# A change to a kernel

A Trainium2 kernel in raw Bass. Each change is traced through the code before it is run; then its result is given, and at the end why.

## The inputs

From the reference program:

~~~python
kernel_name = 'mk_conv_attn_hybrid_d2_conv_nhwc768_r4_b21587'
~~~

The reference program's inputs, by name, type and shape:

~~~text
x: float32 [16, 16, 16, 192]
L0_conv_W1: float32 [48, 192]
L0_conv_b1: float32 [48]
L0_conv_W2: float32 [192, 48]
L0_conv_b2: float32 [192]
L1_attn_Wq: float32 [192, 192]
L1_attn_bq: float32 [192]
L1_attn_Wk: float32 [192, 16]
L1_attn_bk: float32 [16]
L1_attn_Wv: float32 [192, 16]
L1_attn_bv: float32 [16]
L1_ffn_gate_w: float32 [8, 192]
L1_ffn_gate_bank: float32 [8, 192, 384]
L1_ffn_up_bank: float32 [8, 192, 384]
L1_ffn_down_bank: float32 [8, 384, 192]
~~~

## The kernel

This version passes the check below. Parts that the changes do not touch are left out, as marked.

~~~python
import math
from contextlib import ExitStack
import concourse.bass as bass
from concourse import mybir
F32 = mybir.dt.float32
F32R = mybir.dt.float32r
I32 = mybir.dt.int32
ALU = mybir.AluOpType
ACT = mybir.ActivationFunctionType
AX = mybir.AxisListType
P = 128
IMAGES, SIDE, C = 16, 16, 192
SEQ = SIDE * SIDE
TOKENS = IMAGES * SEQ
DH = 48
DP = 64
# ... lines 17 to 23 stand in the diff
QUADS = TILES // QT
HT, HR = 2, 4
LAG = 3
LAG_OUT = LAG + 1
RING = 2
# ... lines 29 to 33 left out
TILES_USED = 2 * TOKENS // P + EXPERTS - 1
TILES_MAX = -(-TILES_USED // XR) * XR
GC = C + CB
ROW = GC + 8
# ... lines 38 to 43 stand in the diff
def turned(i, r):
    return i + r // RING, r % RING
def made(n):
    return n + 1 + RING
def freed(n):
    return n + 1
def bcast(ap, axis, n):
    v = ap.unsqueeze(axis)
    shape = list(v.shape)
    shape[axis] = n
    return v.broadcast_to(shape)
def program(nc, x, xT, w1, w2, lowpass, wqkv, cos, sin, gate, wgu, down, tri, ident, iotas, ytab, out):
    rows = nc.dram_tensor("rows", [TOKENS + P, ROW], F32)
    row_tiles = rows[0:TOKENS, :].rearrange("(t p) c -> p t c", p=P)
    with ExitStack() as whole:
# ... lines 59 to 74 left out
        wa_hi = keep("wa_hi", [P, EXPERTS, 2 * HID], F32R)
# ... lines 76 to 82 left out
        shift, rstd = keep("shift", [P, TILES]), keep("rstd", [P, TILES])
        lg = keep("lg", [P, TILES, EXPERTS])
# ... lines 85 to 97 stand in the diff
    def __init__(self, nc, stack, phase):
        self.nc, self.stack, self.phase = nc, stack, phase
    def sb(self, name, shape, dt=F32):
        return self.stack.enter_context(self.nc.sbuf_tensor(f"{self.phase}_{name}", shape, dt))
    def ps(self, name, shape):
        return self.stack.enter_context(self.nc.psum_tensor(f"{self.phase}_{name}", shape, F32))
# ... lines 104 to 110 stand in the diff
    with ExitStack() as stack:
        a = Scope(nc, stack, "front")
        w1a, w1b, w2s, lp, g, g_hi, g_lo, yt, yt_hl, lp_hi, lp_lo, w2_hi, w2_lo, xta, xtb = (v[:] for v in early)
        y_bias, half = a.sb("y_bias", [P, 1]), a.sb("half", [P, 1])
# ... lines 115 to 124 stand in the diff
        rec, wt = a.sb("rec", [P, RING, QT * HEADS]), a.sb("wt", [P, RING, QT * HEADS])
        stats, mv = a.sb("stats", [P, RING, QT, 6]), a.sb("mv", [P, RING, QT, 2])
        vtmp, minus = a.sb("vtmp", [P, RING, QT]), a.sb("minus", [P, RING, QT])
        zero = a.sb("zero", [P, ROW])
# ... lines 129 to 138 stand in the diff
        down_in = a.sem("down_in")
        sum_done, sum_out = a.sem("sum_done"), a.sem("sum_out")
# ... lines 141 to 145 left out
        hi_done, down_hi_done = a.sem("hi_done"), a.sem("down_hi_done")
        stored = a.sem("stored")
# ... lines 148 to 154 stand in the diff
        stats_done, mv_done = a.sem("stats_done"), a.sem("mv_done")
        eps_done, pow_done, mean_done, dev_done = (a.sem(n) for n in ("eps_done", "pow_done", "mean_done", "dev_done"))
        pool_turn, dve_turn = a.sem("pool_turn"), a.sem("dve_turn")
        early_chain = a.sem("early_chain")
        early_less, early_ex, early_chosen, early_gates = (a.sem(n) for n in ("early_less", "early_ex", "early_chosen", "early_gates"))
        xr_done, rtr_done, rev_done = a.sem("xr_done"), a.sem("rtr_done"), a.sem("rev_done")
# ... lines 161 to 163 left out
        with nc.Block() as block:
            @block.sync
            def _(sp):
                def load_turned(q):
                    at = bass.ts(q, QT * P)
                    sp.dma_start(xta[:, at], xT[0:P, at]).then_inc(xt_in[q], 16)
                    sp.dma_start(xtb[0:CB, at], xT[P:C, at]).then_inc(xt_in[q], 16)
                def load_rows(q):
                    sp.dma_start(xs[:, bass.ts(q, QT), :].rearrange("p t c -> p (t c)"),
                                 x[:, bass.ts(q, QT * XC)]).then_inc(x_in[q], 16)
                def load_weights(e):
                    sp.dma_start(w_lo[:, e].rearrange("p b h -> p (b h)").bitcast(F32), wgu[:, e, :]).then_inc(w_in[e], 16)
                sp.wait_ge(wide, 2)
# ... lines 177 to 188 stand in the diff
                sp.dma_start(wqb[0:CB, :], wqkv[P:C, :]).then_inc(wq_in, 16)
                sp.dma_start(wqb[CB + 1:CB + 2, :], wqkv[C:C + 1, :]).then_inc(wq_in, 16)
                load_rows(1)
# ... lines 192 to 207 stand in the diff
                    sp.dma_start(wd[:, e, 1, :].bitcast(F32), down[:, e, :]).then_inc(down_in, 16)
                for s in range(RING):
                    sp.sem_inc(rows_out[s], 32)
                for q in range(QUADS):
                    s = q % RING
                    sp.wait_ge(xr_done, made(q))
                    sp.dma_start(row_tiles[:, bass.ts(q, QT), 0:C], xr[:, s]).then_inc(rows_out[s], 16)
                    sp.dma_start(row_tiles[:, bass.ts(q, QT), C:GC], xr[:, s, :, P:C]).then_inc(rows_out[s], 16)
                    sp.wait_ge(res_done, made(q))
                    sp.dma_start(out_tiles[:, bass.ts(q, QT), :], xs[:, bass.ts(q, QT), 0:C]).then_inc(base_out[s], 16)
                sp.wait_ge(stored, 16)
                for s in range(RING):
                    sp.wait_ge(rows_out[s], 32 * (QUADS // RING + 1))
                    sp.wait_ge(base_out[s], 16 * (QUADS // RING))
            @block.tensor
            def _(pe):
                for c in (w1_done, fft_done, w2_done, tr_done, rtr_done, proj_done, lg_mm_done):
                    pe.sem_inc(c, RING)
                def in_product(q):
                    s = q % RING
                    pe.wait_ge(xt_in[q], 32)
                    pe.wait_ge(gelu_done, freed(q))
# ... lines 230 to 234 left out
                def lowpass_product(q):
                    s = q % RING
                    pe.wait_ge(g_lo_done, made(q))
                    pe.wait_ge(abs_done, freed(q))
                    for h in range(2):
                        hi, lo = (v[:, s, h].rearrange("p m d -> p (m d)") for v in (g_hi, g_lo))
                        nc.tensor.matmul(ps_f[:, s, 0:SEQ], hi, lp_hi[:, h, :], start=(h == 0), stop=False)
                        nc.tensor.matmul(ps_f[:, s, 0:SEQ], hi, lp_lo[:, h, :], start=False, stop=False)
                        ins = nc.tensor.matmul(ps_f[:, s, 0:SEQ], lo, lp_hi[:, h, :], start=False, stop=(h == 1))
                    ins.then_inc(fft_done, 1)
                def out_product(q):
                    s = q % RING
                    pe.wait_ge(yt_lo_done, made(q))
                    pe.wait_ge(added, freed(q))
                    for m in range(2):
                        for h in range(2):
                            at = ps_c[:, s, m, h * C:(h + 1) * C]
                            both = yt_hl[:, s, m, bass.ts(h, P)]
                            nc.tensor.matmul(at, both, w2_hi, start=True, stop=False)
                            ins = nc.tensor.matmul(at, both, w2_lo, start=False, stop=True)
# ... lines 255 to 264 stand in the diff
                    for t in range(QT):
                        nc.tensor.transpose(ps_a[:, bass.ts(t, P)], xs[:, QT * q + t, 0:P], eye[:])
                        ins = nc.tensor.transpose(ps_b[:, bass.ts(t, P)], xs[:, QT * q + t, P:XC], eye[:])
                    ins.then_inc(tr_done, 1)
                def project(q):
                    s = q % RING
# ... lines 271 to 285 stand in the diff
                        bank = ps_ra[:, bass.ts(k, P)] if k < 4 else ps_rb[:, bass.ts(k - 4, P)]
# ... lines 287 to 318 stand in the diff
                pe.wait_ge(added, made(last - 1))
# ... lines 320 to 334 stand in the diff
                    act.sem_inc(c, RING)
                def gelu(q):
                    s = q % RING
                    act.wait_ge(w1_done, made(q))
                    act.wait_ge(fft_done, freed(q))
                    act.wait_ge(g_lo_done, freed(q))
                    nc.scalar.activation(g[:, s].rearrange("p h m d -> p m h d")[:, :, :, 0:DH],
                                         ps_w1[:, s].rearrange("p (m h d) -> p m h d", m=2, h=2)[:, :, :, 0:DH],
                                         ACT.Gelu).then_inc(g_made, 1)
                    act.wait_ge(g_made, q + 1)
                    nc.scalar.activation(g_hi[:, s], g[:, s], ACT.Copy).then_inc(gelu_done, 1)
                def magnitude(q):
                    s = q % RING
                    act.wait_ge(fft_done, made(q))
                    act.wait_ge(w2_done, freed(q))
                    act.wait_ge(yt_lo_done, freed(q))
                    nc.scalar.activation(yt[:, s, :], ps_f[:, s, 0:SEQ], ACT.Abs, bias=y_bias[:, 0:1])
                    for m in range(2):
                        b = slice(DP * m, DP * (m + 1))
                        ins = nc.scalar.activation(yt_hl[b, s, m, :], ps_f[b, s, 0:SEQ], ACT.Abs, bias=y_bias[b, 0:1])
                    ins.then_inc(abs_done, 1)
                def split(e):
                    act.wait_ge(w_in[e], 16)
                    act.wait_ge(w1_done, made(e))
                    nc.scalar.activation(wa_hi[:, e, :], wa_lo[:, e, :].bitcast(F32), ACT.Copy)
                    nc.scalar.activation(wb_hi[:, e, :], wb_lo[:, e, :].bitcast(F32), ACT.Copy).then_inc(hi_done, 1)
                def split_down(e):
                    nc.scalar.activation(wd[:, e, 0, :], wd[:, e, 1, :].bitcast(F32), ACT.Copy).then_inc(down_hi_done, 1)
# ... lines 363 to 378 stand in the diff
                    act.wait_ge(diff_done, made(q))
                    nc.scalar.activation(ex[:, s], diff[:, s], ACT.Exp, scale=SCALE).then_inc(ex_done, 1)
# ... lines 381 to 392 stand in the diff
                    act.wait_ge(rtr_done, freed(q))
                    act.wait_ge(dev_done, made(q))
                    for t in range(QT):
                        at = QT * q + t
# ... lines 397 to 438 stand in the diff
                    if n == 2:
# ... lines 440 to 455 stand in the diff
                    pool.sem_inc(pool_turn, 1)
                    nc.gpsimd.tensor_scalar(vtmp[:, s, :], xs[:, at, C + 1], EPS, None, ALU.add).then_inc(in_eps, 1)
                    pool.wait_ge(in_eps, made(q))
                    pool.sem_inc(pool_turn, 1)
                    nc.gpsimd.tensor_tensor(rstd[:, at], vtmp[:, s, :], half[:, 0:1].broadcast_to([P, QT]),
# ... lines 461 to 463 left out
                    nc.gpsimd.tensor_tensor(xs[:, at, C + 1], vtmp[:, s, :], rstd[:, at], ALU.mult).then_inc(in_dev, 1)
                def split(e):
                    pool.wait_ge(hi_done, e + 1)
                    pool.sem_inc(pool_turn, 1)
                    nc.gpsimd.tensor_tensor(wa_lo[:, e, :], wa_lo[:, e, :].bitcast(F32), wa_hi[:, e, :].bitcast(F32), ALU.subtract)
                def split_down(e):
                    pool.wait_ge(down_hi_done, e + 1)
                    pool.sem_inc(pool_turn, 1)
                    low = wd[:, e, 1, :]
                    nc.gpsimd.tensor_tensor(low, low.bitcast(F32), wd[:, e, 0, :].bitcast(F32), ALU.subtract)
                def rotate_key(q):
                    s = q % RING
# ... lines 476 to 490 stand in the diff
                    pool.wait_ge(res_done, q + RING)
                    pool.sem_inc(pool_turn, 1)
                    w = wt[:, s].rearrange("p (t h) -> p t h", t=QT)
                    for h in range(2):
# ... lines 495 to 501 stand in the diff
                    pool.wait_ge(mv_done, made(q))
                    pool.sem_inc(pool_turn, 1)
                    nc.gpsimd.tensor_scalar(vtmp[:, s, :], mv[:, s, :, 1], EPS, None, ALU.add).then_inc(eps_done, 1)
                    nc.gpsimd.tensor_scalar(minus[:, s, :], mv[:, s, :, 0], -1.0, None, ALU.mult).then_inc(mean_done, 1)
                    pool.wait_ge(eps_done, made(q))
                    pool.sem_inc(pool_turn, 1)
                    nc.gpsimd.tensor_tensor(rstd[:, at], vtmp[:, s, :], half[:, 0:1].broadcast_to([P, QT]),
                                            ALU.pow).then_inc(pow_done, 1)
                    pool.wait_ge(pow_done, made(q))
                    pool.wait_ge(mean_done, made(q))
                    pool.sem_inc(pool_turn, 1)
# ... lines 513 to 539 stand in the diff
                def g_low(q):
                    s = q % RING
                    dve.wait_ge(gelu_done, made(q))
                    dve.wait_ge(fft_done, freed(q))
                    nc.vector.tensor_tensor(g_lo[:, s], g[:, s], g_hi[:, s].bitcast(F32),
                                            ALU.subtract).then_inc(g_lo_done, 1)
                def yt_low(q):
                    s = q % RING
                    dve.wait_ge(abs_done, made(q))
                    dve.wait_ge(w2_done, freed(q))
                    for m in range(2):
                        b, o = slice(DP * m, DP * (m + 1)), slice(DP * (1 - m), DP * (2 - m))
                        ins = nc.vector.tensor_tensor(yt_hl[o, s, m, :], yt[b, s], yt_hl[b, s, m, :].bitcast(F32),
                                                      ALU.subtract)
                    ins.then_inc(yt_lo_done, 1)
                def finish(q):
                    s = q % RING
                    dve.wait_ge(x_in[q], 16)
                    dve.wait_ge(w2_done, made(q))
                    for m in range(2):
                        at = xs[:, bass.ts(2 * q + m, 2), 0:C]
                        ins = nc.vector.tensor_tensor(
                            at, ps_c[:, s, m, 0:2 * C].rearrange("p (h c) -> p h c", h=2), at, ALU.add)
                    ins.then_inc(added, 1)
                    dve.wait_ge(added, made(q))
                    dve.sem_inc(dve_turn, 1)
                    for t in range(QT):
                        ins = nc.vector.bn_stats(stats[:, s, t, :], xs[:, QT * q + t, 0:C])
                    ins.then_inc(in_stats, 1)
                    dve.wait_ge(in_stats, made(q))
                    dve.sem_inc(dve_turn, 1)
                    for t in range(QT):
                        ins = nc.vector.bn_aggr(xs[:, QT * q + t, C:XC], stats[:, s, t, :])
                    ins.then_inc(in_mv, 1)
# ... lines 574 to 589 stand in the diff
                            out=prod[:, t], in0=ps_q[:, s, t // 2, (t % 2) * QW:(t % 2) * QW + C].rearrange("p (h d) -> p h d", h=HEADS),
                            scalar=rstd[:, bass.ds(QT * q + t, 1)], in1=bcast(kk[:, s, t, :], 1, HEADS), op0=ALU.mult, op1=ALU.mult)
                    ins.then_inc(prod_done, 1)
                    dve.wait_ge(prod_done, made(q))
                    nc.vector.tensor_reduce(score[:, s], prod[:].rearrange("p t h d -> p (t h) d"), AX.X,
                                            ALU.add).then_inc(score_done, 1)
                    dve.wait_ge(score_done, made(q))
                    nc.vector.tensor_tensor(diff[:, s], score[:, s], score[:, s], ALU.subtract).then_inc(diff_done, 1)
                def weights(q):
                    s = q % RING
                    dve.wait_ge(ex_done, made(q))
                    nc.vector.tensor_scalar(den[:, s], ex[:, s], float(HEADS), None, ALU.mult).then_inc(den_done, 1)
# ... lines 602 to 604 left out
                    dve.wait_ge(pv_done, freed(q))
                    nc.vector.tensor_tensor(wt[:, s], den[:, s], rec[:, s], ALU.mult).then_inc(wt_done, 1)
                def residual(q):
# ... lines 608 to 610 left out
                    nc.vector.tensor_tensor(at, at, pv[:], ALU.add).then_inc(res_done, 1)
# ... lines 612 to 617 left out
                    dve.wait_ge(pow_done, freed(q))
                    dve.wait_ge(mean_done, freed(q))
# ... lines 620 to 624 left out
                nc.vector.tensor_tensor(lp_lo, lp, lp_hi.bitcast(F32), ALU.subtract)
                nc.vector.tensor_tensor(w2_lo, w2s, w2_hi.bitcast(F32), ALU.subtract).then_inc(const_lo_done, 1)
# ... lines 627 to 633 stand in the diff
                yt_low(last)
                finish(last - 1)
                finish(last)
                split(0)
                for n in range(QUADS):
                    scores(n)
                    if n:
                        residual(n - 1)
# ... lines 642 to 650 stand in the diff
                    steps[0] += 1
                    dve.wait_ge(early_chain, steps[0])
                dve.wait_ge(desc_in, 16)
                dve.wait_ge(lg_done, made(EARLY // QT - 1))
                n = EARLY * EXPERTS
                free = prod[:].rearrange("p t h d -> p (t h d)")
                work = [free[:, k * n:k * n + n].rearrange("p (t e) -> p t e", e=EXPERTS) for k in range(2)]
                work.append(free[:, 2 * n:2 * n + 12 * EARLY].rearrange("p (k t) -> p k t", k=12))
                choose_experts(nc, dve, then, lg, choice, work, slice(0, EARLY), early_less, early_ex, early_chosen, early_gates)
def choose_experts(nc, dve, then, lg, choice, work, at, diff_done, ex_done, chosen, gates_done):
    pr, m1, m2, both, gates, desc = choice
    tmp, tmp2, red = work
    tt2, ts = nc.vector.tensor_tensor, nc.vector.tensor_scalar
# ... lines 664 to 669 left out
    tt2(lg[:, at], lg[:, at], over(mx), ALU.subtract).then_inc(diff_done, 1)
# ... lines 671 to 686 left out
    tt2(both[:, at], m1[:, at], m2[:, at], ALU.add).then_inc(chosen, 1)
# ... lines 688 to 694 left out
    tt2(gates[:, at], tmp[:], tmp2[:], ALU.add).then_inc(gates_done, 1)
def routing_phase(nc, lg, choice, tri, iotas, row_tiles, idx_map, tile_exp, switch, out, scattered):
    E, T = EXPERTS, TILES
    pr, m1, m2, both, gates, desc = choice
    with ExitStack() as stack:
        a = Scope(nc, stack, "route")
        trit = a.sb("trit", [P, P])
        ones, zero = a.sb("ones", [P, P]), a.sb("zero", [P, C])
# ... lines 703 to 723 left out
        consts_in, gates_out, filled = (a.sem(n) for n in ("consts_in", "gates_out", "filled"))
# ... lines 725 to 729 left out
        with nc.Block() as block:
            @block.sync
            def _(sp):
                for dst, src in consts:
                    sp.dma_start(dst[:], src).then_inc(consts_in, 16)
# ... lines 735 to 738 left out
            def _(pool):
                nc.gpsimd.memset(ones[:], 1.0).then_inc(filled, 1)
                nc.gpsimd.memset(zero[:], 0.0).then_inc(filled, 1)
                pool.wait_ge(filled, 2)
                for k in range(PADS):
                    at = TOKENS + k * P
                    nc.gpsimd.dma_start(out[at:at + P, :], zero[:]).then_inc(scattered[k], 16)
# ... lines 746 to 748 left out
            def _(act):
                act.wait_ge(diff_done, 1)
                nc.scalar.activation(pr[:, EARLY:T], lg[:, EARLY:T], ACT.Exp).then_inc(ex_done, 1)
                act.wait_ge(consts_in, 16 * len(consts))
                def token_at(i, s):
                    q = HR * i + s
                    act.wait_ge(hot_done, q + 1)
                    for k in range(2):
                        for t in range(HT):
                            ins = nc.scalar.activation(hot_a[:, s, k, t, :], hot_j[:, s, k, t, :], ACT.Copy,
                                                       scale=idp[:, k, bass.ds(HT * q + t, 1)])
# ... lines 760 to 764 left out
            def _(pe):
# ... lines 766 to 781 left out
            def _(dve):
# ... lines 783 to 787 left out
                tt2, ts = nc.vector.tensor_tensor, nc.vector.tensor_scalar
# ... lines 789 to 839 left out
def expert_phase(nc, eye, rows, out, wa_hi, wb_hi, w_lo, wd, idx_map, tile_exp, switch, scattered):
    with ExitStack() as stack:
# ... lines 842 to 861 left out
        with nc.Block() as block:
            @block.gpsimd
            def _(pool):
# ... lines 865 to 884 left out
            def _(pe):
# ... lines 886 to 965 left out
            def _(act):
# ... lines 967 to 980 left out
                def weigh(i, r):
# ... lines 982 to 984 left out
                    nc.scalar.activation(yy[:, s].rearrange("p h c -> p (h c)"), ps_y[:, s, 0:2 * C], ACT.Copy,
                                         scale=xt[:, slot, bass.ds(GC + e, 1)]).then_inc(weighed, 1)
# ... lines 987 to 1014 left out
            def _(dve):
# ... lines 1016 to 1021 left out
                nc.vector.tensor_tensor(may_meet[:, 1:TILES_MAX], above[:, 1:TILES_MAX],
                                        switch[0:1, 1:TILES_MAX], ALU.mult).then_inc(meet_done, 1)
                def x_low(i, r):
                    j, s = XR * i + r, r % RING
                    dve.wait_ge(x_hi_done, made(j))
                    nc.vector.tensor_tensor(x_lo[:, s, :], ps_x[:, 0:P], x_hi[:, s, 0:P].bitcast(F32),
                                            ALU.subtract).then_inc(x_lo_done, 1)
                    b = x_hi[CB:P, s, P:2 * P]
                    nc.vector.tensor_tensor(b, ps_x[CB:P, P:2 * P], b.bitcast(F32), ALU.subtract).then_inc(x_lob_done, 1)
                def hidden(i, r):
# ... lines 1032 to 1034 left out
                    nc.vector.tensor_tensor(hid[:, s, :], ps_u[:, s, 0:HID], sg[:, s, :], ALU.mult).then_inc(hid_done, 1)
                def h_low(i, r):
                    j, s = XR * i + r, r % RING
                    dve.wait_ge(h_hi_done, made(j))
                    nc.vector.tensor_tensor(h_lo[:, s, :], ps_h[:, 0:HID], h_hi[:, s, :].bitcast(F32),
                                            ALU.subtract).then_inc(h_lo_done, 1)
                def add_parts(i, r, wait=True):
# ... lines 1042 to 1045 left out
                    nc.vector.tensor_tensor(y[:, r % YR, :], yy[:, s, 0], yy[:, s, 1], ALU.add).then_inc(y_done, 1)
# ... lines 1047 to 1073 left out
            def _(sp):
# ... lines 1075 to 1089 left out
def kernel(**inputs):
# ... lines 1091 to 1095 left out
    get = {k: np.asarray(v) for k, v in inputs.items()}
# ... lines 1097 to 1105 left out
    cos, sin = np.cos(ang).astype(f), np.sin(ang).astype(f)
# ... lines 1107 to 1109 left out
    iotas = [
        rep(np.arange(P)),
        rep(np.tile(EXPERTS - np.arange(EXPERTS), TILES)),
        rep(np.tile((np.arange(TILES) > 0), EXPERTS)),
        np.stack([token, token], 1),
        (TOKENS + 1 + p[:, None]).astype(f),
        (TOKENS + 1 + P * (np.arange(TILES_MAX) % PADS)[None, :] + p[:, None]).astype(f),
    ]
    ytab = np.zeros((P, 1), f)
# ... lines 1119 to 1126 stand in the diff
    arrays = {
        "x": np.pad(x.reshape(TILES, P, C).transpose(1, 0, 2), ((0, 0), (0, 0), (0, XC - C))).reshape(P, TILES * XC),
        "xT": np.ascontiguousarray(x.T),
        "w1": rows(get["L0_conv_W1"].T, get["L0_conv_b1"][None, :]),
        "w2": rows(get["L0_conv_W2"].T, get["L0_conv_b2"][None, :]),
        "lowpass": low.astype(f),
# ... lines 1133 to 1149 left out
    tables = [ap.pop(f"iota{k}") for k in range(len(iotas))]
# ... lines 1151 to 1153 left out
~~~

## The check

Each version is built for the chip and then run in the instruction-level simulator with its race detector on. The run must end, and the outputs must be finite and agree with the reference within bounds. A version can fail by a data race, a semaphore race, a deadlock, NaN or inf, wrong values, a read of memory that it has not written, or a refusal by the build. The simulator fills memory that was never written with NaN and refuses most reads of bytes that still belong to an earlier tile. The race detector takes semaphore waits and drains, with what follows from them, as order. Queue order serves between TensorE's matmuls and transposes, except in the row-tile case below; on another engine it does not order a compute instruction's write after an earlier compute instruction's read, whatever the distance. It also counts as data races, when nothing orders them, two engines on one PSUM bank and 32-partition quadrant, reads included; two matmuls from different row tiles of one tiling mode into one bank and quadrant; and two Pool instructions in which different Q7 cores both read or both write the same 16 partitions, the cores being counted from each operand's start partition. A wait on an engine's compute instruction covers its earlier compute instructions. Most reads of SBUF or PSUM bytes last written under another tensor's name are refused, padding included.

## Change 1, to the kernel above

~~~diff
--- before.py
+++ after.py
@@ -17,7 +17,7 @@
 CB = C - P
 XC = C + 2
 HEADS, HD = 12, 16
-QW = C + 3 * HD
+QW = C + 24 + HD
 EXPERTS, HID = 8, 384
 TILES = TOKENS // P
 QT = 4
@@ -38,6 +38,8 @@
 EARLY = (QUADS - 2) * QT
 DOWN_AT = {2: (0,), 3: (1, 2), 4: (3, 4), 5: (5, 6), 6: (7,)}
 EPS = 1e-5
+WARM = 4
+ROUTE_APART = (5, 7)
 SCALE = HD ** -0.5
 def quad(i, s):
     return RING * i + s
@@ -85,13 +87,13 @@
         wqa, wqb = keep("wqa", [P, QW]), keep("wqb", [CB + 2, QW])
         gate_w = keep("gate_w", [P, 6 * EXPERTS])
         cos_t, sin_t = keep("cos_t", [P, QT, 24]), keep("sin_t", [P, QT, 24])
-        tables = [(gate_w[:], gate)] + [(dst[:, 2 * h:2 * h + 2, :], src.rearrange("(h p) d -> p h d", p=P))
-                                        for dst, src in ((cos_t, cos), (sin_t, sin)) for h in range(2)]
+        rope = [(dst[:, 2 * h:2 * h + 2, :], src.rearrange("(h p) d -> p h d", p=P))
+                for dst, src in ((cos_t, cos), (sin_t, sin)) for h in range(2)]
         scattered = [whole.enter_context(nc.semaphore(f"scattered{s}")) for s in range(SR)]
         with ExitStack() as middle:
             choice = [middle.enter_context(nc.sbuf_tensor(n, [P, TILES, EXPERTS], F32)) for n in ("pr", "m1", "m2", "both", "gates", "desc")]
             front_phase(nc, early, xs, shift, rstd, eye, wa_hi, wb_hi, w_lo, wd, wqa, wqb, cos_t, sin_t, gate_w, lg, choice, rows, row_tiles,
-                        x, xT, w1, w2, lowpass, wgu, down, ytab, ident, wqkv, tables, iotas[1], out)
+                        x, xT, w1, w2, lowpass, wgu, down, ytab, ident, wqkv, gate, rope, iotas[1], out)
             routing_phase(nc, lg, choice, tri, iotas, row_tiles, idx_map, tile_exp, switch, out, scattered)
         expert_phase(nc, eye, rows, out, wa_hi, wb_hi, w_lo, wd, idx_map, tile_exp, switch, scattered)
 class Scope:
@@ -104,7 +106,7 @@
     def sem(self, name):
         return self.stack.enter_context(self.nc.semaphore(f"{self.phase}_{name}"))
 def front_phase(nc, early, xs, shift, rstd, eye, wa_hi, wb_hi, w_lo, wd, wqa, wqb, cos_t, sin_t, gate_w, lg, choice, rows, row_tiles,
-                x, xT, w1, w2, lowpass, wgu, down, ytab, ident, wqkv, tables, desc_table, out):
+                x, xT, w1, w2, lowpass, wgu, down, ytab, ident, wqkv, gate, rope, desc_table, out):
     pr, desc = choice[0], choice[5]
     wa_lo, wb_lo = w_lo[:, :, 0, :], w_lo[:, :, 1, :]
     last = QUADS - 1
@@ -115,10 +117,10 @@
         sel = a.sb("sel", [P, CB + 1])
         xr = a.sb("xr", [P, RING, QT, C])
         xa, xb = a.sb("xa", [P, RING, QT * P]), a.sb("xb", [CB + 2, RING, QT * P])
-        ra = a.sb("ra", [P, 6 * P])
+        ra = a.sb("ra", [P, RING, 6 * P])
         kv, pv = a.sb("kv", [P, RING, QT, QW - C]), a.sb("pv", [P, QT, C])
-        ka, kb, kr = a.sb("ka", [P, QT, 24]), a.sb("kb", [P, QT, 24]), a.sb("kr", [P, QT, 24])
-        kc, kd, kk = a.sb("kc", [P, QT, HD]), a.sb("kd", [P, QT, HD]), a.sb("kk", [P, RING, QT, HD])
+        same, turned = a.sb("same", [P, QT, HD]), a.sb("turned", [P, QT, HD])
+        ka, kb, kk = a.sb("ka", [P, QT, HD]), a.sb("kb", [P, QT, HD]), a.sb("kk", [P, RING, QT, HD])
         prod = a.sb("prod", [P, QT, HEADS, HD])
         score, diff = a.sb("score", [P, RING, QT * HEADS]), a.sb("diff", [P, RING, QT * HEADS])
         ex, den = a.sb("ex", [P, RING, QT * HEADS]), a.sb("den", [P, RING, QT * HEADS])
@@ -129,10 +131,12 @@
         ps_w1, ps_f = a.ps("ps_w1", [P, RING, 512]), a.ps("ps_f", [P, RING, 512])
         ps_c = a.ps("ps_c", [P, RING, 2, 512])
         ps_a, ps_b = ps_w1[:, 0], ps_w1[0:CB + 2, 1]
-        ps_ra, ps_rb = ps_f[:, 0], ps_f[:, 1]
+        def route_banks(q):
+            banks = ps_w1 if q in ROUTE_APART else ps_f
+            return banks[:, 0], banks[:, 1]
         ps_q = ps_c
-        wide, bias_row, w2_filled, filled = a.sem("wide"), a.sem("bias_row"), a.sem("w2_filled"), a.sem("filled")
-        w1_in, consts_in, wq_in, tables_in, desc_in = (a.sem(n) for n in ("w1_in", "consts_in", "wq_in", "tables_in", "desc_in"))
+        wide, bias_row, bias_rest, w2_filled, filled = a.sem("wide"), a.sem("bias_row"), a.sem("bias_rest"), a.sem("w2_filled"), a.sem("filled")
+        w1_in, consts_in, wq_in, rope_in, tables_in, desc_in = (a.sem(n) for n in ("w1_in", "consts_in", "wq_in", "rope_in", "tables_in", "desc_in"))
         xt_in = [a.sem(f"xt_in{q}") for q in range(QUADS)]
         x_in = [a.sem(f"x_in{q}") for q in range(QUADS)]
         w_in = [a.sem(f"w_in{e}") for e in range(EXPERTS)]
@@ -148,7 +152,7 @@
         tr_done, ev_done = a.sem("tr_done"), a.sem("ev_done")
         proj_done, kv_done, kk_done = a.sem("proj_done"), a.sem("kv_done"), a.sem("kk_done")
         lg_mm_done, lg_done = a.sem("lg_mm_done"), a.sem("lg_done")
-        rope_step = a.sem("rope_step")
+        rope_made, rope_step = a.sem("rope_made"), a.sem("rope_step")
         prod_done, score_done, diff_done = a.sem("prod_done"), a.sem("score_done"), a.sem("diff_done")
         ex_done, den_done, rec_done, wt_done = a.sem("ex_done"), a.sem("den_done"), a.sem("rec_done"), a.sem("wt_done")
         pv_done, res_done = a.sem("pv_done"), a.sem("res_done")
@@ -177,12 +181,12 @@
                 sp.dma_start(w1a[:, 0:DH], w1[0:P, :]).then_inc(w1_in, 16)
                 sp.dma_start(w1b[:, 0:DH], w1[P:C + 1, :]).then_inc(w1_in, 16)
                 load_turned(0)
-                load_turned(1)
                 sp.dma_start(lp, lowpass.rearrange("(h p) s -> p h s", p=P)).then_inc(consts_in, 16)
                 sp.wait_ge(w2_filled, 1)
                 sp.dma_start(w2s[0:DH + 1, :], w2).then_inc(consts_in, 16)
                 sp.dma_start(w2s[DP:DP + DH + 1, :], w2).then_inc(consts_in, 16)
                 sp.dma_start(y_bias[:], ytab).then_inc(consts_in, 16)
+                load_turned(1)
                 load_rows(0)
                 load_turned(2)
                 sp.dma_start(wqa[:], wqkv[0:P, :]).then_inc(wq_in, 16)
@@ -192,16 +196,18 @@
                 for q in range(3, QUADS):
                     load_turned(q)
                     load_rows(q - 1)
-                    if q > 3:
+                    if q == 3:
+                        for dst, src in rope:
+                            sp.dma_start(dst, src).then_inc(rope_in, 16)
+                    else:
                         load_weights(q - 4)
                 load_rows(last)
                 sp.dma_start(eye[:], ident).then_inc(tables_in, 16)
-                for dst, src in tables:
-                    sp.dma_start(dst, src).then_inc(tables_in, 16)
+                sp.dma_start(gate_w[:], gate).then_inc(tables_in, 16)
                 for e in range(4, EXPERTS):
                     load_weights(e)
                 sp.dma_start(desc[:], desc_table).then_inc(desc_in, 16)
-                sp.wait_ge(filled, 3)
+                sp.wait_ge(filled, 2)
                 sp.dma_start(rows[TOKENS:TOKENS + P, :], zero[:]).then_inc(stored, 16)
                 sp.wait_ge(w2_done, made(last))
                 for e in range(EXPERTS):
@@ -255,10 +261,10 @@
                     ins.then_inc(w2_done, 1)
                 def column_sums():
                     pe.wait_ge(wq_in, 3 * 16)
-                    pe.wait_ge(filled, 2)
-                    nc.tensor.matmul(ps_f[0:CB + 1, 1, 0:QW], sel[:], wqa[:], start=True, stop=False)
-                    nc.tensor.matmul(ps_f[0:CB + 1, 1, 0:QW], sel[0:CB, :], wqb[0:CB, :], start=False,
-                                     stop=True).then_inc(sum_done, 1)
+                    pe.wait_ge(filled, 4)
+                    at = ps_c[0:CB + 1, 1, 1, 0:QW]
+                    nc.tensor.matmul(at, sel[:], wqa[:], start=True, stop=False)
+                    nc.tensor.matmul(at, sel[0:CB, :], wqb[0:CB, :], start=False, stop=True).then_inc(sum_done, 1)
                 def turn(q):
                     pe.wait_ge(in_dev, made(q))
                     pe.wait_ge(ev_done, q + RING)
@@ -271,15 +277,20 @@
                     pe.wait_ge(prod_done, freed(q))
                     pe.wait_ge(kv_done, freed(q))
                     pe.wait_ge(ev_done, made(q))
-                    for t in range(QT):
-                        at = ps_q[:, s, t // 2, (t % 2) * QW:(t % 2 + 1) * QW]
-                        nc.tensor.matmul(at, xa[:, s, bass.ts(t, P)], wqa[:], start=True, stop=False)
-                        ins = nc.tensor.matmul(at, xb[:, s, bass.ts(t, P)], wqb[:], start=False, stop=True)
-                    ins.then_inc(proj_done, 1)
+                    for h in range(2):
+                        for t in range(2 * h, 2 * h + 2):
+                            at = ps_q[:, s, h, (t % 2) * QW:(t % 2 + 1) * QW]
+                            nc.tensor.matmul(at, xa[:, s, bass.ts(t, P)], wqa[:], start=True, stop=False)
+                            ins = nc.tensor.matmul(at, xb[:, s, bass.ts(t, P)], wqb[:], start=False, stop=True)
+                        ins.then_inc(proj_done, 1)
                 def turn_route(q):
                     s = q % RING
-                    pe.wait_ge(rev_done, q + RING)
-                    pe.wait_ge(lg_done, q + RING)
+                    ps_ra, ps_rb = route_banks(q)
+                    if q == ROUTE_APART[0]:
+                        pe.wait_ge(ev_done, made(last))
+                    before = q - 1 if q < ROUTE_APART[0] else q - 2
+                    pe.wait_ge(rev_done, made(before))
+                    pe.wait_ge(lg_done, made(before))
                     pe.wait_ge(xr_done, made(q))
                     flat = xr[:, s].rearrange("p t c -> p (t c)")
                     for k in range(6):
@@ -287,32 +298,38 @@
                         ins = nc.tensor.transpose(bank, flat[:, bass.ts(k, P)], eye[:])
                     ins.then_inc(rtr_done, 1)
                 def logits(q):
+                    s = q % RING
+                    ps_ra, ps_rb = route_banks(q)
                     pe.wait_ge(rev_done, made(q))
                     for h in range(2):
                         pair = ps_rb[:, bass.ds(2 * P + 2 * h * EXPERTS, 2 * EXPERTS)]
                         for k in range(3):
-                            ins = nc.tensor.matmul(pair, ra[:, bass.ts(3 * h + k, P)], gate_w[:, bass.ts(k, 2 * EXPERTS)],
+                            ins = nc.tensor.matmul(pair, ra[:, s, bass.ts(3 * h + k, P)], gate_w[:, bass.ts(k, 2 * EXPERTS)],
                                                    start=(k == 0), stop=(k == 2))
                     ins.then_inc(lg_mm_done, 1)
+                pe.wait_ge(filled, 2)
+                for _ in range(WARM):
+                    nc.tensor.matmul(ps_f[:, 0, 0:SEQ], zero[:, 0:P], zero[:, 0:SEQ], start=True, stop=True)
                 pe.wait_ge(w1_in, 2 * 16)
                 pe.wait_ge(bias_row, 1)
                 in_product(0)
                 in_product(1)
                 pe.wait_ge(const_lo_done, 1)
                 lowpass_product(0)
-                pe.wait_ge(bias_row, 2)
+                lowpass_product(1)
+                pe.wait_ge(bias_rest, 1)
                 in_product(2)
+                out_product(0)
                 column_sums()
-                pe.wait_ge(sum_out, 1)
-                lowpass_product(1)
-                out_product(0)
                 for q in range(3, QUADS):
                     in_product(q)
                     lowpass_product(q - 1)
+                    if q == 3:
+                        pe.wait_ge(sum_out, 1)
                     out_product(q - 2)
                 lowpass_product(last)
                 out_product(last - 1)
-                pe.wait_ge(tables_in, 16 * (len(tables) + 1))
+                pe.wait_ge(tables_in, 2 * 16)
                 pe.wait_ge(gelu_done, made(last))
                 turn(0)
                 out_product(last)
@@ -320,15 +337,19 @@
                 project(0)
                 turn(1)
                 pe.wait_ge(added, made(last))
-                for n in range(QUADS + LAG_OUT):
+                for n in range(QUADS):
                     if n + 1 < QUADS:
                         project(n + 1)
                     if n + 2 < QUADS:
                         turn(n + 2)
                     if n >= LAG_OUT:
                         logits(n - LAG_OUT)
-                    if 0 <= n - LAG < QUADS:
+                    if n >= LAG:
                         turn_route(n - LAG)
+                for q in range(QUADS - LAG, QUADS):
+                    turn_route(q)
+                    logits(q - 1)
+                logits(last)
             @block.scalar
             def _(act):
                 for c in (gelu_done, abs_done, ev_done, xr_done, rev_done, kv_done, lg_done, ex_done):
@@ -363,16 +384,18 @@
                 def out_of_psum(q):
                     s = q % RING
                     act.wait_ge(tr_done, made(q))
-                    act.wait_ge(proj_done, freed(q))
+                    if q >= RING:
+                        act.wait_ge(proj_done, 2 * (q - RING) + 2 + RING)
                     nc.scalar.activation(xa[:, s, :], ps_a, ACT.Copy)
                     nc.scalar.activation(xb[:, s, :], ps_b, ACT.Copy).then_inc(ev_done, 1)
                 def copy_key_value(q):
                     s = q % RING
-                    act.wait_ge(proj_done, made(q))
                     act.wait_ge(pv_done, freed(q))
-                    for t in range(QT):
-                        ins = nc.scalar.activation(kv[:, s, t, :], ps_q[:, s, t // 2, (t % 2) * QW + C:(t % 2 + 1) * QW],
-                                                   ACT.Copy, scale=rstd[:, bass.ds(QT * q + t, 1)])
+                    for h in range(2):
+                        act.wait_ge(proj_done, 2 * q + h + 1 + RING)
+                        for t in range(2 * h, 2 * h + 2):
+                            ins = nc.scalar.activation(kv[:, s, t, :], ps_q[:, s, h, (t % 2) * QW + C:(t % 2 + 1) * QW],
+                                                       ACT.Copy, scale=rstd[:, bass.ds(QT * q + t, 1)])
                     ins.then_inc(kv_done, 1)
                 def exponential(q):
                     s = q % RING
@@ -381,12 +404,14 @@
                 def copy_logits(q):
                     act.wait_ge(lg_mm_done, made(q))
                     nc.scalar.activation(lg[:, bass.ts(q, QT), :],
-                                         ps_rb[:, bass.ds(2 * P, QT * EXPERTS)].rearrange("p (t e) -> p t e", t=QT),
+                                         route_banks(q)[1][:, bass.ds(2 * P, QT * EXPERTS)].rearrange("p (t e) -> p t e", t=QT),
                                          ACT.Copy).then_inc(lg_done, 1)
                 def route_out_of_psum(q):
                     act.wait_ge(rtr_done, made(q))
-                    nc.scalar.activation(ra[:, 0:4 * P], ps_ra, ACT.Copy)
-                    nc.scalar.activation(ra[:, 4 * P:6 * P], ps_rb[:, 0:2 * P], ACT.Copy).then_inc(rev_done, 1)
+                    s = q % RING
+                    ps_ra, ps_rb = route_banks(q)
+                    nc.scalar.activation(ra[:, s, 0:4 * P], ps_ra, ACT.Copy)
+                    nc.scalar.activation(ra[:, s, 4 * P:6 * P], ps_rb[:, 0:2 * P], ACT.Copy).then_inc(rev_done, 1)
                 def norm_route(q):
                     s = q % RING
                     act.wait_ge(rows_out[s], 32 * (q // RING) + 32)
@@ -397,42 +422,40 @@
                         ins = nc.scalar.activation(xr[:, s, t, :], xs[:, at, 0:C], ACT.Identity, bias=shift[:, bass.ds(at, 1)],
                                                    scale=rstd[:, bass.ds(at, 1)])
                     ins.then_inc(xr_done, 1)
+                act.wait_ge(filled, 1)
+                nc.scalar.activation(vtmp[:, 0, 0:1], half[:], ACT.Gelu)
                 act.wait_ge(consts_in, 4 * 16)
-                act.wait_ge(filled, 1)
                 nc.scalar.activation(lp_hi, lp, ACT.Copy)
                 nc.scalar.activation(w2_hi, w2s, ACT.Copy).then_inc(const_hi_done, 1)
                 gelu(0)
                 gelu(1)
                 magnitude(0)
+                magnitude(1)
                 gelu(2)
                 act.wait_ge(sum_done, 1)
-                nc.scalar.activation(wqb[CB:CB + 1, :], ps_f[CB:CB + 1, 1, 0:QW], ACT.Copy).then_inc(sum_out, 1)
-                magnitude(1)
+                nc.scalar.activation(wqb[CB:CB + 1, :], ps_c[CB:CB + 1, 1, 1, 0:QW], ACT.Copy).then_inc(sum_out, 1)
                 for q in range(3, QUADS):
                     gelu(q)
                     magnitude(q - 1)
                     if q > 3:
                         split(q - 4)
                 magnitude(last)
+                nc.scalar.activation(ex[:, 0, 0:1], half[:], ACT.Exp)
                 out_of_psum(0)
                 split(4)
                 copy_key_value(0)
                 out_of_psum(1)
-                for n in range(QUADS + LAG_OUT):
-                    if n < QUADS:
-                        exponential(n)
+                for n in range(QUADS):
                     if n + 1 < QUADS:
                         copy_key_value(n + 1)
+                    if n >= LAG_OUT:
+                        copy_logits(n - LAG_OUT)
+                    exponential(n)
                     if n + 2 < QUADS:
                         out_of_psum(n + 2)
-                    if n >= LAG_OUT:
-                        copy_logits(n - LAG_OUT)
-                    if 0 <= n - LAG < QUADS:
+                    if n >= LAG:
                         route_out_of_psum(n - LAG)
-                    if n == EARLY // QT + LAG_OUT - 1:
-                        act.wait_ge(early_less, 1)
-                        nc.scalar.activation(pr[:, 0:EARLY], lg[:, 0:EARLY], ACT.Exp).then_inc(early_ex, 1)
-                    if 0 <= n - RING < QUADS:
+                    if n >= RING:
                         norm_route(n - RING)
                     if n < EXPERTS - 5:
                         split(5 + n)
@@ -440,16 +463,41 @@
                         act.wait_ge(down_in, 16 * EXPERTS)
                     for e in DOWN_AT.get(n, ()):
                         split_down(e)
+                norm_route(last - 1)
+                copy_logits(last - 3)
+                route_out_of_psum(last - 2)
+                copy_logits(last - 2)
+                act.wait_ge(early_less, 1)
+                nc.scalar.activation(pr[:, 0:EARLY], lg[:, 0:EARLY], ACT.Exp).then_inc(early_ex, 1)
+                norm_route(last)
+                route_out_of_psum(last - 1)
+                copy_logits(last - 1)
+                route_out_of_psum(last)
+                copy_logits(last)
             @block.gpsimd
             def _(pool):
                 for c in (in_eps, in_pow, in_dev, pow_done, eps_done, mean_done, dev_done, kk_done, pv_done):
                     pool.sem_inc(c, RING)
                 nc.gpsimd.memset(g, 0.0)
                 nc.gpsimd.memset(half[:], -0.5).then_inc(filled, 1)
-                nc.gpsimd.memset(sel[:, 0:CB], 0.0)
+                nc.gpsimd.memset(zero[:], 0.0).then_inc(filled, 1)
+                nc.gpsimd.memset(sel[:, 0:CB], 0.0).then_inc(filled, 1)
                 nc.gpsimd.memset(sel[:, CB:CB + 1], -1.0).then_inc(filled, 1)
-                nc.gpsimd.memset(zero[:], 0.0).then_inc(filled, 1)
-                pool.wait_ge(filled, 3)
+                pool.wait_ge(filled, 4)
+                nc.gpsimd.memset(xtb[CB:CB + 1, 2 * QT * P:], 1.0).then_inc(bias_rest, 1)
+                pool.wait_ge(bias_rest, 1)
+                pool.wait_ge(rope_in, 16 * len(rope))
+                near, far = slice(0, HD), slice(8, 8 + HD)
+                nc.gpsimd.tensor_tensor(ka[:], cos_t[:, :, near], cos_t[:, :, near], ALU.mult)
+                nc.gpsimd.tensor_tensor(kb[:], sin_t[:, :, far], sin_t[:, :, near], ALU.mult).then_inc(rope_made, 1)
+                pool.wait_ge(rope_made, 1)
+                nc.gpsimd.tensor_tensor(same[:], ka[:], kb[:], ALU.subtract).then_inc(rope_made, 1)
+                pool.wait_ge(rope_made, 2)
+                nc.gpsimd.tensor_tensor(ka[:], sin_t[:, :, near], cos_t[:, :, near], ALU.mult)
+                nc.gpsimd.tensor_tensor(kb[:], cos_t[:, :, far], sin_t[:, :, near], ALU.mult).then_inc(rope_made, 1)
+                pool.wait_ge(rope_made, 3)
+                nc.gpsimd.tensor_tensor(turned[:], ka[:], kb[:], ALU.subtract).then_inc(rope_made, 1)
+                pool.wait_ge(rope_made, 4)
                 def in_deviation(q):
                     s, at = q % RING, bass.ts(q, QT)
                     pool.wait_ge(in_mv, made(q))
@@ -476,15 +524,10 @@
                     pool.wait_ge(kv_done, made(q))
                     pool.wait_ge(prod_done, freed(q))
                     pool.sem_inc(pool_turn, 1)
-                    nc.gpsimd.tensor_tensor(ka[:], kv[:, s, :, 0:24], cos_t[:], ALU.mult)
-                    nc.gpsimd.tensor_tensor(kb[:], kv[:, s, :, 8:32], sin_t[:], ALU.mult).then_inc(rope_step, 1)
-                    pool.wait_ge(rope_step, 3 * q + 1)
-                    nc.gpsimd.tensor_tensor(kr[:], ka[:], kb[:], ALU.add).then_inc(rope_step, 1)
-                    pool.wait_ge(rope_step, 3 * q + 2)
-                    nc.gpsimd.tensor_tensor(kc[:], kr[:, :, 0:HD], cos_t[:, :, 0:HD], ALU.mult)
-                    nc.gpsimd.tensor_tensor(kd[:], kr[:, :, 8:8 + HD], sin_t[:, :, 0:HD], ALU.mult).then_inc(rope_step, 1)
-                    pool.wait_ge(rope_step, 3 * q + 3)
-                    nc.gpsimd.tensor_tensor(kk[:, s], kc[:], kd[:], ALU.subtract).then_inc(kk_done, 1)
+                    nc.gpsimd.tensor_tensor(ka[:], kv[:, s, :, near], same[:], ALU.mult)
+                    nc.gpsimd.tensor_tensor(kb[:], kv[:, s, :, far], turned[:], ALU.mult).then_inc(rope_step, 1)
+                    pool.wait_ge(rope_step, q + 1)
+                    nc.gpsimd.tensor_tensor(kk[:, s], ka[:], kb[:], ALU.add).then_inc(kk_done, 1)
                 def weigh_value(q):
                     s = q % RING
                     pool.wait_ge(wt_done, made(q))
@@ -495,7 +538,7 @@
                         t = slice(2 * h, 2 * h + 2)
                         ins = nc.gpsimd.tensor_tensor(pv[:, t, :].rearrange("p t (h d) -> p t h d", h=HEADS),
                                                       bcast(w[:, t, :], 3, HD),
-                                                      bcast(kv[:, s, t, 2 * HD:3 * HD], 2, HEADS), ALU.mult)
+                                                      bcast(kv[:, s, t, 24:24 + HD], 2, HEADS), ALU.mult)
                     ins.then_inc(pv_done, 1)
                 def deviation(q):
                     s, at = q % RING, bass.ts(q, QT)
@@ -513,27 +556,28 @@
                     nc.gpsimd.tensor_tensor(shift[:, at], minus[:, s, :], rstd[:, at], ALU.mult).then_inc(dev_done, 1)
                 for q in range(QUADS - 1):
                     in_deviation(q)
-                    if q > 1:
+                    if 1 < q < QUADS - 2:
                         split(q - 2)
-                pool.wait_ge(tables_in, 16 * (len(tables) + 1))
                 rotate_key(0)
                 in_deviation(last)
                 for n in range(QUADS):
                     if n + 1 < QUADS:
                         rotate_key(n + 1)
+                    if n < EXPERTS - 4:
+                        split(4 + n)
                     weigh_value(n)
                     if n:
                         deviation(n - 1)
+                    if n > 3:
+                        split_down(n - 4)
                 deviation(last)
-                for e in range(5, EXPERTS):
-                    split_down(e)
+                split_down(4)
             @block.vector
             def _(dve):
                 nc.vector.memset(w1a, 0.0).then_inc(wide, 1)
                 nc.vector.memset(w1b, 0.0).then_inc(wide, 1)
                 nc.vector.memset(xtb[CB:CB + 1, 0:2 * QT * P], 1.0).then_inc(bias_row, 1)
                 nc.vector.memset(w2s, 0.0).then_inc(w2_filled, 1)
-                nc.vector.memset(xtb[CB:CB + 1, 2 * QT * P:], 1.0).then_inc(bias_row, 1)
                 for c in (g_lo_done, yt_lo_done, added, in_stats, in_mv, prod_done, score_done, diff_done, den_done,
                           rec_done, wt_done, res_done, stats_done, mv_done):
                     dve.sem_inc(c, RING)
@@ -574,16 +618,13 @@
                 def split(e):
                     dve.wait_ge(hi_done, e + 1)
                     nc.vector.tensor_tensor(wb_lo[:, e, :], wb_lo[:, e, :].bitcast(F32), wb_hi[:, e, :].bitcast(F32), ALU.subtract)
-                    if e > 4:
-                        nc.vector.tensor_tensor(wa_lo[:, e, :], wa_lo[:, e, :].bitcast(F32), wa_hi[:, e, :].bitcast(F32),
-                                                ALU.subtract)
                 def split_down(e):
                     dve.wait_ge(down_hi_done, e + 1)
                     low = wd[:, e, 1, :]
                     nc.vector.tensor_tensor(low, low.bitcast(F32), wd[:, e, 0, :].bitcast(F32), ALU.subtract)
                 def scores(q):
                     s = q % RING
-                    dve.wait_ge(proj_done, made(q))
+                    dve.wait_ge(proj_done, 2 * q + 2 + RING)
                     dve.wait_ge(kk_done, made(q))
                     for t in range(QT):
                         ins = nc.vector.scalar_tensor_tensor(
@@ -627,7 +668,10 @@
                 g_low(0)
                 g_low(1)
                 yt_low(0)
-                for q in range(2, QUADS):
+                yt_low(1)
+                g_low(2)
+                finish(0)
+                for q in range(3, QUADS):
                     g_low(q)
                     yt_low(q - 1)
                     finish(q - 2)
@@ -642,9 +686,11 @@
                     weights(n)
                     if n + 1 < EXPERTS:
                         split(n + 1)
-                    if 2 < n:
-                        split_down(n - 3)
+                    if n + 1 == QUADS:
+                        split_down(5)
                 residual(last)
+                split_down(6)
+                split_down(7)
                 steps = [0]
                 def then(ins):
                     ins.then_inc(early_chain, 1)
@@ -1119,8 +1165,8 @@
     ytab[[DH, DP + DH]] = 1.0
     rows = lambda *v: np.ascontiguousarray(np.concatenate(v, 0))
     wk, bk = get["L1_attn_Wk"], get["L1_attn_bk"]
-    wqkv = rows(np.concatenate([get["L1_attn_Wq"], wk, wk, get["L1_attn_Wv"]], 1),
-                np.concatenate([get["L1_attn_bq"], bk, bk, get["L1_attn_bv"]])[None, :])
+    wqkv = rows(np.concatenate([get["L1_attn_Wq"], wk, wk[:, 0:8], get["L1_attn_Wv"]], 1),
+                np.concatenate([get["L1_attn_bq"], bk, bk[0:8], get["L1_attn_bv"]])[None, :])
     gate_w = get["L1_ffn_gate_w"].T
     none, blank = np.zeros((CB, EXPERTS), f), np.zeros((P, EXPERTS), f)
     wgu = np.concatenate([get["L1_ffn_gate_bank"], get["L1_ffn_up_bank"]], 2).transpose(1, 0, 2)
~~~

### Trace

1. Hunks, in order.
- `QW = C + 24 + HD`: 240 becomes 232. `WARM`, `ROUTE_APART = (5, 7)` are added.
- `tables` becomes `rope` (4 DMAs) plus `gate`.
- `ra` gets a ring. `kr`, `kc`, `kd` go. `same`, `turned` come.
- `route_banks` picks `ps_w1` for quads 5 and 7.
- Semaphores `bias_rest`, `rope_in`, `rope_made` are added.
- SP load order changes, and its `filled` wait becomes 2.
- PE: `column_sums` moves to `ps_c` slot 1 bank 1. `project` increments `proj_done` twice. `turn_route`, `logits`, warm matmuls, prologue and tail change.
- ACT: dummy Gelu and Exp, per-half `copy_key_value`, new order.
- Pool: memsets, rope products, three-operation `rotate_key`, splits.
- DVE: `bias_row`, splits, the `scores` wait, prologue order.
- Host: `wqkv` with 24 key columns.

2. Key algebra. The old form is `kr[j] = k[j]cos[j] + k[j+8]sin[j]` and `kk[j] = kr[j]cos[j] - kr[j+8]sin[j]`, with k of period 16. Expanded, k[j] is multiplied by cos[j]² − sin[j+8]sin[j], which is `same`. k[j+8] is multiplied by sin[j]cos[j] − cos[j+8]sin[j], which is `turned`. `far` is 8:24, inside 24 columns. The value sits at 24:40 of `kv`, whose width is 232−192 = 40. The host row is 192+16+8+16 = 232. Two halves take 464 fp32, under the 512 of a bank.

3. `filled`: half gives 1, zero 2, sel 3 and 4, all from Pool. ACT's dummy Gelu waits 1 and reads `half`. The warm matmuls wait 2 and read `zero`, width ROW = 264, columns 0:256. `column_sums` waits 4. SP waits 2 for `zero`. The warm output is `ps_f` bank 0, later overwritten by `lowpass_product(0)` on the same engine with no reader between.

4. Does the ACT dummy write to `vtmp[:, 0, 0:1]` race with Pool's `vtmp` write in `in_deviation(0)`? Pool waits `in_mv`, which needs `finish(0)`, `w2_done`, `yt_lo_done` and ACT's `abs_done`, a later ACT instruction. It is ordered. `ex[:, 0, 0:1]` precedes `exponential(0)`, which waits `diff_done`, reached through `ev_done` of `out_of_psum(0)`, again later than the dummy.

5. `xtb` row CB: DVE writes columns 0:1024 and Pool writes the rest with `bias_rest`. PE waits `bias_rest` before `in_product(2)`. This memset starts at partition 64, so the Q7 core count differs; it is fenced by `filled` 4 before and `bias_rest` 1 after.

6. Rope products: `rope_in` reaches 64 with 4 DMAs, issued at SP's q == 3 behind no Pool-dependent wait. `ka`/`kb` are rewritten only after `rope_made` 2, when `same` has been computed. `turned` finishes at 4, which is waited. The local name `turned` shadows the module function only inside `front_phase`; no printed line there calls it.

7. `rotate_key` reuse of `ka`. Trip 0 follows `rope_made` 4. Trip 1 follows `in_deviation(last)`, whose wait on Pool's own `in_eps` covers kk(0)'s read. Trip 2 waits `kv_done` for quad 2; ACT got there through `pv_done` ≥ freed(2) = 3, which is `weigh_value(0)`, issued after kk(1). Trip 7 goes the same way through `weigh_value(5)`, issued after kk(6). `rope_step` is q+1 with one increment each.

8. PE and ACT prologue. PE: in 0, in 1, low 0, low 1, in 2, out 0, sums. ACT: gelu 0, 1, magnitude 0, 1, gelu 2, sum copy. DVE: g 0, g 1, yt 0, yt 1, g 2, finish 0. `lowpass_product(1)` needs g_lo(1) and initial credit. gelu(2) needs `fft_done` 3, lowpass 0. `out_product(0)` needs yt_lo(0). No cycle appears. `column_sums` writes `ps_c[0:65, 1, 1]`; the next writer of that bank is `out_product(1)`, after `sum_out` 1 at q == 3. DVE's `finish(0)` reads slot 0, other banks.

9. `proj_done` starts at 2 and gains 2 per quad. Half h of q waits 2q+h+3; `scores` waits 2q+4; `out_of_psum(q)` waits 2(q−2)+4, that is both halves of q−2. While ACT reads bank h=0, PE writes bank h=1: separate banks. DVE's read of the same banks waits `kk_done`, which follows `kv_done`, so ACT has left. `project(q)` waits `prod_done` and `kv_done` of q−2.

10. Route banks. Main loop: at n=4 PE does logits(0), turn_route(1). Tail: turn_route(5), logits(4), turn_route(6), logits(5), turn_route(7), logits(6), logits(7). For q=5 the banks are `ps_w1`, also the turn banks; `ev_done` ≥ made(7) = 10 closes all eight turns. q=6 waits rev and lg of 4, the last user of `ps_f`; q=7 waits those of 5. q=0 waits made(−1) = 2, the initial value.

11. `ra` slot reuse: `route_out_of_psum(q)` overwrites what logits(q−2) reads. It waits `rtr_done` of q, and turn_route(q) is issued after logits(q−2) in every trip, tail included; the Trainium skill states that matmuls complete in program order. Closed.

12. ACT tail against PE: norm_route(6) needs rtr(4), issued at n=7. copy_logits(4) follows turn_route(5), which needs xr(5), made at n=7. route_out(5), then copy_logits(5) after turn_route(6), which needs xr(6), already made. `early_less` needs DVE past lg_done(5) and the last residual and splits; none wait on a later ACT line. norm_route(7) needs rtr(5) and dev(7). Then route 6, logits 6, route 7, logits 7 match PE.

13. Main loop with `copy_key_value(n+1)` before `exponential(n)`: it needs pv(n−1), which needs wt(n−1) from exponential(n−1). Pool's `split(4+n)` is met by ACT's earlier trip: hi(4) before the loop, hi(5) at n=0, hi(6) at n=1, hi(7) at n=2. No cycle.

14. Split coverage: Pool `wa_lo` gets 0–3 from q=2..5 and 4–7 from n=0..3. Down splits: Pool 0–3 at n=4..7, then 4; DVE 5 at n=7, then 6 and 7. Each occurs once, each behind `down_hi_done`.

15. `tables_in` is 32 with `eye` and `gate_w`. `ra` adds 3072 bytes; the rope tiles, `kv` and weights give back about 1 KiB, a net growth near 2.1 KiB. The total rests on tile declarations left out, so it cannot be formed.

16. No fault stands. The riskiest new access is the transpose of quad 5 into `ps_w1`, still the turn banks, closed by `pe.wait_ge(ev_done, made(last))`. Residual doubt is the unformed space total and unseen users of `proj_done`. The forecast is a pass.

Verdict before the run: it passes the check (chance of passing: 86 in 100).

### Result

The version passed the check. It also gave the right result on a Trainium2 chip.

## Why change 1 passed

A near version failed with a semaphore race:

~~~text
SemaphoreRace: PE (I-177) waits for semaphore $105 front_bias_row >= 1, which can be met by DVE (I-1392) (incremented it to 1) and also by Pool (I-1080) (incremented it to 2): on hardware the wait may pass after either.
~~~

From that version to this one:

~~~diff
--- before.py
+++ after.py
@@ -136,5 +136,5 @@
             return banks[:, 0], banks[:, 1]
         ps_q = ps_c
-        wide, bias_row, w2_filled, filled = a.sem("wide"), a.sem("bias_row"), a.sem("w2_filled"), a.sem("filled")
+        wide, bias_row, bias_rest, w2_filled, filled = a.sem("wide"), a.sem("bias_row"), a.sem("bias_rest"), a.sem("w2_filled"), a.sem("filled")
         w1_in, consts_in, wq_in, rope_in, tables_in, desc_in = (a.sem(n) for n in ("w1_in", "consts_in", "wq_in", "rope_in", "tables_in", "desc_in"))
         xt_in = [a.sem(f"xt_in{q}") for q in range(QUADS)]
@@ -318,5 +318,5 @@
                 lowpass_product(0)
                 lowpass_product(1)
-                pe.wait_ge(bias_row, 2)
+                pe.wait_ge(bias_rest, 1)
                 in_product(2)
                 out_product(0)
@@ -485,6 +485,6 @@
                 nc.gpsimd.memset(sel[:, CB:CB + 1], -1.0).then_inc(filled, 1)
                 pool.wait_ge(filled, 4)
-                nc.gpsimd.memset(xtb[CB:CB + 1, 2 * QT * P:], 1.0).then_inc(bias_row, 1)
-                pool.wait_ge(bias_row, 2)
+                nc.gpsimd.memset(xtb[CB:CB + 1, 2 * QT * P:], 1.0).then_inc(bias_rest, 1)
+                pool.wait_ge(bias_rest, 1)
                 pool.wait_ge(rope_in, 16 * len(rope))
                 near, far = slice(0, HD), slice(8, 8 + HD)
~~~

The easiest place to break is the bias row of `xtb`, because its two memsets now sit on two engines. DVE writes columns 0:1024 with `.then_inc(bias_row, 1)`. Pool writes the rest after `pool.wait_ge(filled, 4)`, and nothing orders that memset against DVE's.

In the near version Pool also incremented `bias_row`. The message names the pair: PE's wait for `front_bias_row >= 1` could be met by DVE (I-1392) or by Pool (I-1080). If Pool came first, PE could pass the wait before `in_product(0)` with DVE's columns unwritten. That version's chip behaviour is not run.

Here Pool's increment goes to `bias_rest`. So `pe.wait_ge(bias_row, 1)` has only DVE's memset behind it, and `pe.wait_ge(bias_rest, 1)` before `in_product(2)` has only Pool's. `pool.wait_ge(bias_rest, 1)` likewise names one increment. In the kernel before the change both increments of `bias_row` came from DVE in queue order, so value 1 could mean only the first memset.

The deciding rule comes from the message: an increment that a wait does not count, but that can meet it in place of one that it counts, must be ordered after that wait or after the increments that it counts. The Trainium skill's page "Trainium Architecture — The Big Picture", which calls the engines independent processors that synchronize only through semaphores, supports the hazard.

The trace in hindsight. The forecast was right. Step 5 came nearest to the real risk: it pairs Pool's memset with `bias_rest` before `in_product(2)`, but names no semaphore for DVE's columns. It never asked which increments could meet `pe.wait_ge(bias_row, 1)`, so it passed over the danger without naming it. Step 16 put the quad 5 transpose first; its line, `pe.wait_ge(ev_done, made(last))`, does close that access at 10. The pass settles step 15's space total, which rested on left-out declarations, and step 16's doubt about unseen users of `proj_done`.

To carry over. When one of two increments of 1 of a semaphore moves to another engine, check every wait below the full count: if the increment that it does not count is ordered neither after the wait nor after the increment that it counts, either can meet it, so give that increment such an order or, as here, its own semaphore.
